# A change to a kernel

A Trainium2 kernel in raw Bass. Each change is traced through the code before it is run; then its result is given, and at the end why.

## The inputs

From the reference program:

~~~python
kernel_name = 'mk_seq_postln_d1_jaxref_r4_957358'
_drawn_inputs = setup_inputs
def setup_inputs(seed: int=0):
    np.random.seed(seed)
    _w = jnp.asarray
    def _L0_attn_setup():
        import jax, jax.numpy as jnp
        import numpy as np
        N_HEAD = 16
        def _rope_cos_sin(T, D):
            half = D // 2
            i = jnp.arange(half, dtype=jnp.float32)
            alpha = 1.0 / 10000.0 ** (2.0 * i / D)
            ang = jnp.arange(T, dtype=jnp.float32)[:, None] * alpha
            return (jnp.cos(ang), jnp.sin(ang))
        def _apply_rope(t, cos, sin):
            half = t.shape[-1] // 2
            xr, xi = (t[..., :half], t[..., half:])
            return jnp.concatenate([xr * cos - xi * sin, xr * sin + xi * cos], axis=-1)
        key = jax.random.key(seed)
        ks = jax.random.split(key, 5)
        B, T, C = (4, 512, 256)
        s = 0.02
        x = jax.random.normal(ks[0], (B, T, C), jnp.float32)
        wq = jax.random.normal(ks[1], (C, C), jnp.float32) * s
        wk = jax.random.normal(ks[2], (C, C), jnp.float32) * s
        wv = jax.random.normal(ks[3], (C, C), jnp.float32) * s
        wp = jax.random.normal(ks[4], (C, C), jnp.float32) * s
        zb = jnp.zeros((C,), jnp.float32)
        return {'x': x, 'wq': wq, 'bq': zb, 'wk': wk, 'bk': zb, 'wv': wv, 'bv': zb, 'wp': wp, 'bp': zb}
    _L0_attn_in = _L0_attn_setup()
    def _L0_ffn_setup():
        import jax, jax.numpy as jnp
        import numpy as np
        TOP_K = 8
        NUM_EXPERTS = 32
        HIDDEN = 256
        EXPERT_DIM = 128
        key = jax.random.key(seed)
        k1, k2, k3, k4 = jax.random.split(key, 4)
        hidden_states = jax.random.normal(k1, (1, 512, HIDDEN), dtype=jnp.float32)
        gate_w = jax.random.normal(k2, (NUM_EXPERTS, HIDDEN), dtype=jnp.float32) * 0.02
        gate_up_w = jax.random.normal(k3, (NUM_EXPERTS, 2 * EXPERT_DIM, HIDDEN), dtype=jnp.float32) * 0.02
        down_w = jax.random.normal(k4, (NUM_EXPERTS, HIDDEN, EXPERT_DIM), dtype=jnp.float32) * 0.02
        return {'hidden_states': hidden_states, 'gate_w': gate_w, 'gate_up_w': gate_up_w, 'down_w': down_w}
    _L0_ffn_in = _L0_ffn_setup()
    _d = {'L0_attn_x': _L0_attn_in['x'], 'L0_attn_wq': _L0_attn_in['wq'], 'L0_attn_bq': _L0_attn_in['bq'], 'L0_attn_wk': _L0_attn_in['wk'], 'L0_attn_bk': _L0_attn_in['bk'], 'L0_attn_wv': _L0_attn_in['wv'], 'L0_attn_bv': _L0_attn_in['bv'], 'L0_attn_wp': _L0_attn_in['wp'], 'L0_attn_bp': _L0_attn_in['bp'], 'L0_ffn_gate_w': _L0_ffn_in['gate_w'], 'L0_ffn_gate_up_w': _L0_ffn_in['gate_up_w'], 'L0_ffn_down_w': _L0_ffn_in['down_w']}
    _x0 = _d['L0_attn_x']
    _d['L0_attn_x'] = jax.random.normal(jax.random.fold_in(jax.random.key(seed), 1), (16, 512, 256), dtype=_x0.dtype)
    del _x0
    return _d
def setup_inputs(seed=0):
    import zlib
    import numpy as np
    out = dict(_drawn_inputs(seed))
    spreads = {'L0_attn_bq': (0.0, 0.8),
     'L0_attn_bk': (0.0, 0.8),
     'L0_attn_bv': (0.0, 0.1),
     'L0_attn_bp': (0.0, 0.1)}
    factors = {'L0_attn_wq': 8.0,
     'L0_attn_wk': 8.0,
     'L0_attn_wv': 4.666,
     'L0_ffn_gate_w': 8.0,
     'L0_ffn_gate_up_w': 8.0,
     'L0_ffn_down_w': 8.0}
    for name, (base, spread) in spreads.items():
        noise = np.random.default_rng([zlib.crc32(name.encode()), seed]).standard_normal(out[name].shape)
        drawn = base * np.exp(spread * noise) if base else spread * noise
        out[name] = jnp.asarray(drawn.astype(out[name].dtype))
    for name, factor in factors.items():
        out[name] = (out[name] * factor).astype(out[name].dtype)
    return out
~~~

## The kernel

This version passes the check below. Parts that the changes do not touch are left out, as marked.

~~~python
from contextlib import ExitStack
import numpy as np
import concourse.bass as bass
import concourse.mybir as mybir
F32 = mybir.dt.float32
BF16 = mybir.dt.bfloat16
F16 = mybir.dt.float16
I32 = mybir.dt.int32
ALU = mybir.AluOpType
ACT = mybir.ActivationFunctionType
AX = mybir.AxisListType
P = 128
B, T, C = 16, 512, 256
H, D = 16, 16
E, F, TOPK = 32, 128, 8
NT = T // P
# ... lines 17 to 23 left out
DV = D + 1
VW = NT * H * DV + D
MUNITS = [(3, h, 1) for h in range(4)] + [(2, h, 1) for h in range(4)] + [(1, 0, 2), (1, 2, 2), (0, 0, 4)]
NM = len(MUNITS)
SLOT_X = (0, 1)
SLOT_Q = (2, 3)
SLOT_V = (5, 6)
SLOT_K = (7, 8)
SLOT_PARTS = ((3, 4, 5, 6), (8, 9, 10, 12))
SLOT_DEN = 4
# ... lines 34 to 41 stand in the diff
SLOT_X1 = (24, 25)
# ... lines 43 to 52 stand in the diff
MSLOT = {at: m for m, at in enumerate(PLACES)}
MHALF = 4
SPLIT, TURN, ROWS_K = (1, 2), (2, 2), 3
PREP_K = 2
BLK = 256
GROUPS = ((0, 8), (8, 13), (13, 16))
NG = len(GROUPS)
GMAX = max(hi - lo for lo, hi in GROUPS)
RS = [(hi - lo) * T + BLK for lo, hi in GROUPS]
NDUMMY = 32
NROW = [E * rs + NDUMMY * BLK for rs in RS]
MB = GMAX * T // BLK
NSLOT = [((hi - lo) * T * TOPK // BLK + E) // 2 for lo, hi in GROUPS]
SLOT0 = [sum(NSLOT[:g]) for g in range(NG + 1)]
S = SLOT0[-1]
LAG = 2
TWO_Y = STEPS
COMBINE = ((SLOT0[1] + 4, SLOT0[2] + 2), (SLOT0[2] + 4, SLOT0[3] + 2), (SLOT0[3] + 4, SLOT0[3] + 16))
NK = COMBINE[-1][1]
NXR = 4
NYG = 12
NACC = 4
NREG = 8
RT = 11
VT = 7
WT = 7
TPARTS = [-(-2 * n // P) for n in NSLOT]
TB = [0]
for parts in TPARTS:
    TB.append(TB[-1] + 13 + 9 * parts)
def plan():
    units_at = {}
    for (lo, hi), (first, last) in zip(GROUPS, COMBINE):
        units = list(range(lo * NT * TOPK, hi * NT * TOPK))
        for k, n in enumerate(units):
# ... lines 88 to 90 left out
GROUP_OF = [g for g in range(NG) for _ in range(NSLOT[g])]
def batch_group(b):
    return [g for g, (lo, hi) in enumerate(GROUPS) if lo <= b < hi][0]
def table_of(i):
    return [g for g, (lo, hi) in enumerate(GROUPS) if hi == i]
def y_bank(n):
    return (6, 7)[n % 2] if n // 2 >= TWO_Y else 7
# ... lines 98 to 109 left out
def odd_plan():
    bank, at = {}, [0]
    def take(i, *job):
        bank[job] = 6 if i >= B else 4 + at[0] % 3
# ... lines 114 to 124 left out
    for m, (k, place) in enumerate(PLACES):
        if k >= MHALF:
            take(0, "max", 1, m)
    for i in range(B + 2):
        for e in range(STEPS):
            g, k = e // LE, e % LE
            end, nxt = 1 <= i <= B, i <= B - 2
            for place in range(3):
                if place == 0 and e == SLOT_TABLE_OUT and table_of(i - 1):
                    take(i, "table", i - 1)
                if place == 1:
                    if e in SLOT_X and nxt:
                        take(i, "x", i + 1, SLOT_X.index(e))
                    if e in SLOT_Q and nxt:
                        take(i, "qk", i + 1, 0, SLOT_Q.index(e))
                    if e in SLOT_K and nxt:
                        take(i, "qk", i + 1, 1, SLOT_K.index(e))
                    if e in SLOT_V and nxt:
                        take(i, "v", i + 1, SLOT_V.index(e))
                    if e in SLOT_PROJECT and end:
                        take(i, "project", i - 1, SLOT_PROJECT.index(e))
                    if e in SLOT_X1 and end:
                        take(i, "x1", i - 1, SLOT_X1.index(e))
                    if e == SLOT_ROUTER and end:
                        take(i, "router", i - 1)
                if place == 2 and e == SLOT_RANK and end:
                    take(i, "rank", i - 1)
                n = max_group(i, e)
                if n is not None:
                    if (k, place) in MSLOT:
                        take(i, "max", n, MSLOT[k, place])
                    if (k, place) == TURN:
# ... lines 157 to 168 left out
def build(nc, x, wq, bq, wk, bk, wv, bv, wp, bp, gate_w, gate_up_w, down_w,
          cos_t, sin_t, ident_h, mask_h, route_h, zeros_h, out, NB=B):
    parts_dram = nc.dram_tensor("qk_parts", [B, 2, H * KS, T], BF16, kind="Internal").ap()
# ... lines 172 to 174 left out
    xsort = [nc.dram_tensor(f"x_sorted{k}", [NROW[k], 2 * C], F16, kind="Internal").ap() for k in range(NG)]
    ysort = [nc.dram_tensor(f"y_sorted{k}", [NROW[k], C], I32, kind="Internal").ap() for k in range(NG)]
    with ExitStack() as ctx:
# ... lines 178 to 200 left out
        before = sb("before", [P, P], BF16)
# ... lines 202 to 204 left out
        tcol, st2 = [tiny[:, 0:6], tiny[:, 40:46]], tiny[:, 6:12]
        mv2, ve2, rs2 = tiny[:, 12:16].rearrange("p (r k) -> p r k", r=2), tiny[:, 16:18], tiny[:, 18:20]
        sm, ve, rs, rinv, rc = tiny[:, 20:24], tiny[:, 24:28], tiny[:, 28:32], tiny[:, 32:34], tiny[:, 34:36]
# ... lines 208 to 210 left out
        route = sb("route", [P, 2 + NG * E + MB])
        jcol, m256 = [route[:, k:k + 1] for k in range(2)], route[:, 2 + NG * E:2 + NG * E + MB]
        base0 = [route[:, 2 + g * E:2 + (g + 1) * E] for g in range(NG)]
# ... lines 214 to 231 left out
        eq = x1T[:, :, :].rearrange("p a t -> p (a t)")
        nbm = eq[:, 0:E * MB].rearrange("p (e m) -> p e m", e=E)
# ... lines 234 to 239 left out
        msk = mk[:, NT:2 * NT, :]
        le = lg
        val = lg2
        pos8 = v8
        base = sb("base", [P, E])
        idx = sb("idx", [P, B, NT * TOPK], I32)
        w8 = sb("w8", [P, B, NT * TOPK])
        cum = [eq[:, at:at + 16 + E] for at in (E * MB, E * MB + 16 + E)]
        nbk = eq[:, E * MB + 2 * (16 + E):E * MB + 2 * (16 + E) + E]
        cnt = lg2[:, 0, :]
        ind = lg2[:, 1, :]
        tab = sb("tab", [3, 2 * S], I32)
        ztab = sb("ztab", [1, NG, E], I32)
# ... lines 253 to 270 left out
        ps = ctx.enter_context(nc.psum_tensor("ps", [P, 8, 512], F32))
# ... lines 272 to 284 left out
        s_p1q = sem("s_p1q"); s_rope = sem("s_rope"); s_pp = sem("s_pp"); s_rot = sem("s_rot"); s_part = sem("s_part"); s_rest = sem("s_rest"); s_spl2 = sem("s_spl2"); s_qkw = sem("s_qkw")
# ... lines 286 to 295 left out
        s_rt = sem("s_rt"); s_le = sem("s_le"); s_rank = sem("s_rank"); s_val = sem("s_val"); s_idx = sem("s_idx"); s_w8 = sem("s_w8")
        s_scat = sem("s_scat"); s_tail = sem("s_tail")
        s_tcomp = sem("s_tcomp"); s_ttr = sem("s_ttr"); s_tab = sem("s_tab")
# ... lines 299 to 303 left out
        s_yc = [sem("s_yc0"), sem("s_yc1")]
        s_ys = [sem("s_ys0"), sem("s_ys1")]
# ... lines 306 to 313 left out
        def wait(eng, s, value):
            if value > 0:
                eng.wait_ge(s, value)
        def has(i, lo, hi):
            return lo <= i <= hi
# ... lines 319 to 331 left out
        def along(v, n):
            return v.rearrange("p (m o) -> p m o", o=1).to_broadcast([P, v.shape[1], n])
        def under(v, m):
            return v.rearrange("p (o n) -> p o n", o=1).to_broadcast([P, m, v.shape[1]])
# ... lines 336 to 338 left out
        class Table:
            def __init__(self, eng, row, top):
                self.eng, self.row, self.top = eng, row, top
                self.regs = [eng.alloc_register(f"block_{row}_{k}") for k in range(NREG)]
                self.values = {}
            def load(self, n):
                g = GROUP_OF[n // 2]
                j = n - 2 * SLOT0[g]
                assert j % NREG == 0
                count = min(NREG, 2 * NSLOT[g] - j)
                if j == 0:
                    wait(self.eng, s_tab, g + 1)
                self.eng.load(self.regs[0:count], tab[self.row:self.row + 1, n:n + count])
                for k in range(count):
                    self.values[n + k] = self.eng.snap(self.regs[k], min_val=0, max_val=self.top[g])
            def __call__(self, n):
                if n not in self.values:
                    self.load(n)
# ... lines 357 to 359 left out
        def _(sp):
            for dst, src in ((ident[:, :], ident_h), (cosT[:, :], cos_t), (sinT[:, :], sin_t)):
                sp.dma_start(dst, src).then_inc(s_cst, 16)
            for dst, src in ((bqc, bq), (bkc, bk)):
                for r in range(2):
                    sp.dma_start(dst[:, r:r + 1], src.rearrange("(h r j o) -> r h j o", h=H, r=2, o=1)[r]).then_inc(s_cst, 16)
            for kc in range(NC):
                sp.dma_start(bvc[:, kc:kc + 1], bv.rearrange("(n p o) -> n p o", p=P, o=1)[kc]).then_inc(s_cst, 16)
            sp.dma_start(bias[:, :], bp.rearrange("(o c) -> o c", o=1).to_broadcast([P, C])).then_inc(s_cst, 16)
# ... lines 369 to 371 left out
            for n, src in enumerate((wq, wk)):
                for r in range(2):
                    sp.dma_start(x1T[:, n, r * C:(r + 1) * C],
                                 src.rearrange("(h r j) c -> r h j c", h=H, r=2)[r]).then_inc(s_wnat, 16)
# ... lines 376 to 380 left out
            for g in range(NG):
                sp.dma_start(xsort[g][E * RS[g]:E * RS[g] + BLK, :].rearrange("(a b) c -> a (b c)", a=16),
                             zeros_h.rearrange("(a b) c -> a (b c)", a=16)).then_inc(s_tail, 16)
            def load_stack(m):
# ... lines 385 to 388 left out
                for n, dst in enumerate((qs, ks)):
                    sp.dma_start(dst[0:KS, r, :, :],
# ... lines 391 to 402 left out
                sp.dma_start(den[:, :], att_dram[b][:, 1, 0, :].rearrange("h (c k) -> h c k", c=P // H)).then_inc(s_dn, 16)
            def reciprocals_out(b):
                wait(sp, s_yr, b + 1)
                sp.dma_start(rec_dram[b], den[:, :]).then_inc(s_rw, 16)
            def reciprocals_in(b):
                wait(sp, s_rw, 16 * (b + 1))
                wait(sp, s_yn, 2 * b)
                wait(sp, s_p1v, 2 * min(b + 3, NB))
                wait(sp, s_p1q, 4 * min(b + 3, NB))
                for c in range(NC):
# ... lines 413 to 419 stand in the diff
            def write_parts(b, n):
                runs = (((0, 3, 0), (3, 2, 0), (5, 1, 0)), ((0, 3, 0), (3, 2, 1), (5, 1, 2)))[n]
                wait(sp, s_pp, 2 * b + n + 1)
                dst = parts_dram[b, n].rearrange("(p r a) t -> r p a t", r=2, a=6)
                for half in range(2):
                    for at, count, part in runs:
                        src = pbuf[:, half, part:part + count, :] if n == 0 else \
                            pbuf[:, half, part:part + 1, :].to_broadcast([P, count, T])
                        sp.dma_start(dst[half][:, at:at + count, :], src).then_inc(s_qkw, 16)
# ... lines 429 to 442 stand in the diff
                g = GROUP_OF[n // 2]
                if n == 2 * SLOT0[g]:
                    wait(sp, s_scat, 512 * GROUPS[g][1])
                    wait(sp, s_tail, 16 * (NG + E * (g + 1)))
                if n == 0:
                    wait(sp, s_st, 64 * NB)
                wait(sp, s_xt, n - NXR + 1)
                src = xsort[g][bass.ds(x_row(n), BLK), :].rearrange("(p m) c -> p m c", m=2)
                sp.dma_start(xnat[:, n % NXR, :, :], src).then_inc(s_xs[n % NXR], 16)
            def block_out(n):
                wait(sp, s_yc[n % 2], n // 2 + 1)
                dst = ysort[GROUP_OF[n // 2]][bass.ds(y_row(n), BLK), :].rearrange("(p m) c -> p m c", m=2)
                sp.dma_start(dst, ysb[:, n % 2, :, :].bitcast(I32)).then_inc(s_ys[n % 2], 16)
            def sum_rows(q):
                b, t = q // NT, q % NT
                if q == 0:
                    wait(sp, s_x1s, 16 * NB)
# ... lines 460 to 467 left out
            def end_of_batch(i, e):
                if e == 0:
                    residual_rows(i - 1)
                if e == SLOT_DEN:
                    denominators_in(i - 1)
                if e == SLOT_REC_OUT:
                    reciprocals_out(i - 1)
                if e == SLOT_REC_IN:
                    reciprocals_in(i - 1)
# ... lines 477 to 485 stand in the diff
            load_stack(1)
            max_rows(0)
            for i in range(NB):
                nxt = has(i, 0, NB - 2)
                for e in range(STEPS):
                    m, k = NQ * i + e // LE, e % LE
                    if k == 0 and m + 2 < NQ * NB:
                        load_stack(m + 2)
                    if k == ROWS_K and m + 1 < NQ * NB:
# ... lines 495 to 503 left out
            for k in range(NK):
                i, e = NB + k // STEPS, k % STEPS
                if i == NB:
# ... lines 507 to 513 left out
                for n in UNITS_AT.get(k - 1, ()):
                    q, c = n // TOPK, n % TOPK
                    if c == TOPK - 1 and q > 0:
                        rows_out(q - 1)
                for n in UNITS_AT.get(k, ()):
                    q, c = n // TOPK, n % TOPK
# ... lines 520 to 528 left out
        def _(pool):
# ... lines 530 to 532 left out
            def rsqrt(b):
                wait(pool, s_ln1, LN * b + LN)
                nc.gpsimd.tensor_scalar(ve[:, :], mv[:, :, 1], 1.0, EPS, ALU.mult, ALU.add).then_inc(s_ve, 1)
# ... lines 536 to 540 left out
            def scatter(b, t):
# ... lines 542 to 545 left out
                for k in range(TOPK):
                    at = idx[:, b, t * TOPK + k:t * TOPK + k + 1]
                    pool.indirect_dma_start(xsort[g][:, :], bass.IndirectOffsetOnAxis(ap=at, axis=0),
                                            xhl[:, t, :], None).then_inc(s_scat, 16)
            def gather(n):
                b, t, k = n // (NT * TOPK), n // TOPK % NT, n % TOPK
                g = batch_group(b)
                if n == 0:
                    wait(pool, s_st, 64 * NB)
                if n == GROUPS[g][0] * NT * TOPK:
# ... lines 556 to 558 left out
                at = idx[:, b, t * TOPK + k:t * TOPK + k + 1]
                pool.indirect_dma_start(yg[:, n % NYG, :].bitcast(I32), None, ysort[g][:, :],
                                        bass.IndirectOffsetOnAxis(ap=at, axis=0)).then_inc(s_yg[n % NYG], 16)
            def last_rsqrt(q):
                r = q % 2
                wait(pool, s_cmb, 4 * q + 4)
                nc.gpsimd.tensor_scalar(ve2[:, r:r + 1], mv2[:, r, 1:2], 1.0, EPS, ALU.mult, ALU.add).then_inc(s_ve2, 1)
# ... lines 566 to 570 left out
            for i in range(NB + 2):
                for e in range(STEPS):
                    if e == 0 and i >= 2:
                        scatter(i - 2, 1)
                    if e == 2 and i + 2 < NB:
                        load_x(i + 2)
                    if e in (5, 10) and i >= 2:
                        scatter(i - 2, (5, 10).index(e) + 2)
                    if e == SLOT_NORM[0] and has(i, 1, NB):
                        rsqrt(i - 1)
                    if e == SLOT_NORM[2] and has(i, 1, NB):
                        store_x1(i - 1)
                    if e == 29 and has(i, 1, NB):
                        scatter(i - 1, 0)
            for n in range(B * NT * TOPK):
                gather(n)
                if n % TOPK == 6 and n >= 2 * TOPK - 2:
                    last_rsqrt(n // TOPK - 1)
            last_rsqrt(B * NT - 1)
        @block.tensor
        def _(pe):
# ... lines 592 to 601 left out
            def xpose4(k, src):
                for n in range(4):
                    last = nc.tensor.transpose(ps[:, k, n * P:(n + 1) * P], src(n), ident[:, :])
# ... lines 605 to 608 left out
            for n, m in enumerate((0, 1)):
                xpose4(n, lambda k: x1T[:, m, (k % 2) * C + (k // 2) * P:(k % 2) * C + (k // 2) * P + P]).then_inc(s_wT, 1)
            for n, nat in enumerate((wv_nat, wp_nat)):
# ... lines 612 to 619 left out
            def prepare(stage, e):
# ... lines 621 to 630 left out
                if stage == 1 and e in (2, 3):
# ... lines 632 to 637 left out
                    src = (mxd, rwide)[e - 2]
                    for j in range(2):
                        last = nc.tensor.transpose(ps[:, k, j * P:(j + 1) * P], src[:, j * P:(j + 1) * P], ident[:, :])
# ... lines 641 to 725 left out
            def rank(b):
                wait(pe, s_rt, RT * b + 2 * NT + 2)
                k = odd.take(s_val, VT * b + 3, "rank", b)
                o = ps[:, k, 0:(NT + 1) * E]
                for n in range(NT + 1):
                    src = mk[:, NT - n:2 * NT + 1 - n, :].rearrange("p t e -> p (t e)")
                    last = mmul(o, (ones if n else before)[:, :], src, start=(n == 0), stop=(n == NT))
                last.then_inc(s_rank, 1)
            def table_transpose(g):
                wait(pe, s_tcomp, TB[g + 1])
                k = odd.take(s_tab, g + 1, "table", GROUPS[g][1])
                for part in range(TPARTS[g]):
                    last = nc.tensor.transpose(ps[0:3, k, part * P:(part + 1) * P], tcol[part][:, 0:3], ident[:, :])
# ... lines 739 to 746 left out
            expert = Table(pe, 0, [E - 1] * NG)
            def block_turn(n):
# ... lines 749 to 756 left out
                for c in range(2 * NC):
                    for m in range(2):
                        last = nc.tensor.transpose(o[:, c * BLK + m * P:c * BLK + (m + 1) * P],
                                                   xnat[:, r, m, c * P:(c + 1) * P], identh[:, :])
                last.then_inc(s_xt, 1)
            def gate_or_up(s, m):
                bank, used, done = ((BANK_G, s_t1, s_g), (BANK_U, s_t2, s_u))[m]
                k = bank[s % 2]
                if s == 0 and m == 0:
                    pe.wait_ge(s_exp, 64 * NB)
# ... lines 767 to 769 left out
                for a in range(2):
# ... lines 771 to 774 left out
                    def weights(w, kc):
                        return w[:, bass.ds(e, 1), kc, m, :].rearrange("p o f -> p (o f)")
                    last = hilo(ps[:, k, a * BLK:(a + 1) * BLK],
# ... lines 778 to 780 left out
            def down(s, a):
# ... lines 782 to 784 left out
                if n == 0:
                    wait(pe, s_yv, NQ * NB)
                elif n == 2 * TWO_Y:
                    wait(pe, *odd.last[k])
                else:
                    last_in_bank = n - 1 if s < TWO_Y else n - 2
                    wait(pe, s_yc[last_in_bank % 2], last_in_bank // 2 + 1)
                d_hi, d_lo = (dn[:, bass.ds(e, 1), p, :].rearrange("p o c -> p (o c)") for p in range(2))
                for m in range(2):
                    o = ps[:, k, m * C:(m + 1) * C]
                    h_hi, h_lo = (h[:, r, a * BLK + m * P:a * BLK + (m + 1) * P] for h in (hh, hl))
# ... lines 796 to 799 left out
            def odd_job(i, e, place):
                end, nxt = has(i, 1, NB), has(i, 0, NB - 2)
                if place == 0 and e == SLOT_TABLE_OUT:
                    for t in table_of(i - 1):
                        table_transpose(t)
                if place == 1:
                    if e in SLOT_X and nxt:
                        p1_transpose(i + 1, SLOT_X.index(e))
                    if e in SLOT_Q and nxt:
                        p1_qk(i + 1, 0, SLOT_Q.index(e))
                    if e in SLOT_K and nxt:
                        p1_qk(i + 1, 1, SLOT_K.index(e))
# ... lines 812 to 873 left out
        def _(act):
# ... lines 875 to 877 left out
            for n, dst in enumerate((wqT, wkT, wvT, wpT)):
                act.wait_ge(s_wT, n + 1)
                actv(dst[:, :, :].rearrange("p a b -> p (a b)"), ps[:, n, :], ACT.Copy).then_inc(s_wev, 1)
# ... lines 881 to 915 left out
            def x1_out(b, kc):
                wait(act, s_gt, b)
                wait(act, s_w8, WT * b)
                for g in table_of(b):
                    wait(act, s_tcomp, TB[g + 1])
                wait(act, s_x1t, 2 * b + kc + 1)
                actv(x1T[:, kc, :], ps[:, odd_bank("x1", b, kc), :], ACT.Copy).then_inc(s_x1T, 1)
            def router_exp(b):
                wait(act, s_rt, RT * b + RT)
                actv(le[:, :, :], lg[:, :, :], ACT.Exp).then_inc(s_le, 1)
# ... lines 926 to 931 left out
            def part_copy(b, n, part):
                at = 2 * b + n
                if part == 0:
                    wait(act, s_rot, 2 * at + 2)
# ... lines 936 to 938 left out
                actv(pbuf[:, :, part, :], qf[:, :, :], ACT.Copy).then_inc(s_part, 1)
            def values(b, v):
# ... lines 941 to 943 left out
                dst = vx[:, at:at + 2 * H * DV].rearrange("p (m h d) -> p m h d", m=2, h=H)
                actv(dst[:, :, :, 0:D], ps[:, odd_bank("v", b, v), :].rearrange("p (m h d) -> p m h d", m=2, h=H),
# ... lines 946 to 968 left out
            expert = Table(act, 0, [E - 1] * NG)
            def block_copy(n):
                if n >= 2 * S:
                    return
                if n == 0:
                    wait(act, s_pv, 4 * NQ * NB)
# ... lines 975 to 977 left out
            def tanh(s):
                wait(act, s_g, s + 1)
                wait(act, s_h, s - 1)
                for a in range(2):
                    actv(hf[:, s % 2, a * BLK:(a + 1) * BLK], ps[:, BANK_G[s % 2], a * BLK:(a + 1) * BLK], ACT.Tanh,
                         scale=mgh[:, bass.ds(expert(2 * s + a), 1)]).then_inc(s_th, 1)
# ... lines 984 to 1002 left out
            for i in range(NB):
                nxt, end = has(i, 0, NB - 2), has(i, 1, NB)
                for e in range(STEPS):
# ... lines 1006 to 1014 left out
                    if e in SLOT_X and nxt:
                        x_out(i + 1, SLOT_X.index(e))
                    if e in SLOT_X1 and end:
                        x1_out(i - 1, SLOT_X1.index(e))
                    if e in SLOT_V and nxt:
                        values(i + 1, SLOT_V.index(e))
                    for n in range(2):
                        if e in SLOT_PARTS[n][1:3] and nxt:
                            part_copy(i + 1, n, SLOT_PARTS[n][1:3].index(e))
# ... lines 1024 to 1031 left out
            attention_out(NB - 1, NQ - 1)
            for n in range(2):
                block_copy(n)
            for k in range(S + LAG):
                i, e = NB + k // STEPS, k % STEPS
# ... lines 1037 to 1044 left out
                if e == SLOT_NORM[2] and i == NB:
                    ln_norm(i - 1)
                if e in SLOT_X1 and i == NB:
                    x1_out(i - 1, SLOT_X1.index(e))
# ... lines 1049 to 1052 left out
                if e == SLOT_SPLIT and i == NB:
                    upper_rows(i - 1)
                if e == SLOT_RANK and i == NB:
                    router_exp(i - 1)
        @block.vector
        def _(dve):
# ... lines 1059 to 1071 left out
            V.tensor_copy(base[:, :], base0[0]).then_inc(s_set, 1)
            for kc in range(NC):
                V.tensor_copy(x1[:, 2 + kc, 0:P], bvc[:, kc:kc + 1].to_broadcast([P, P])).then_inc(s_set, 1)
            dve.wait_ge(s_set, N_SET)
            dve.wait_ge(s_bmm, 1)
            V.tensor_tensor(bias[:, :], bias[:, :], ps[:, BANK_PV, 0:C], ALU.add).then_inc(s_bias, 1)
            def measure(stage, e):
                if stage == 0:
                    r = e % 2
                    dve.wait_ge(s_row[r], 16 * (e // 2 + 1))
                    V.tensor_reduce(mx2[:, r, :], rows_gu(r), axis=AX.X, op=ALU.max,
# ... lines 1083 to 1088 left out
                    V.reciprocal(rcp[:, r, :], mgu[:, e, :]).then_inc(s_sv, 1)
                    V.scalar_tensor_tensor(out=mm[:, e:e + 1], in0=mgu[:, e, 0:1], scalar=4.0, in1=mgu[:, e, 1:2],
                                           op0=ALU.mult, op1=ALU.mult).then_inc(s_mm, 1)
            def prepare(stage, e):
                n = e + E * stage - 1
                if 0 <= n < E:
                    dve.wait_ge(s_shi, n + 1)
                    V.tensor_tensor(gu_lo[:, n].rearrange("p a b f -> p (a b f)"), ps[:, odd_bank("gu", n), :],
                                    gu_hi[:, n].rearrange("p a b f -> p (a b f)"), ALU.subtract).then_inc(s_slo, 1)
# ... lines 1098 to 1101 left out
                if stage == 1 and e == 2:
                    dve.wait_ge(s_fin, 1)
                    V.tensor_reduce(rinv[:, :], ps[:, odd_bank("fin", 0), 0:C].rearrange("p (m f) -> p m f", m=NC), axis=AX.X,
# ... lines 1105 to 1108 left out
                    V.reciprocal(rinv[:, :], rc[:, :]).then_inc(s_mid, 1)
                    dve.wait_ge(s_mid, 3)
                    V.tensor_copy(rwide.rearrange("p (m f) -> p m f", m=NC), along(rinv[:, :], P)).then_inc(s_mid, 1)
                    V.tensor_scalar(mgh[:, :], mgu[:, :, 0], 0.5, None, ALU.mult).then_inc(s_mid, 1)
                n = e - 4
                if stage == 1 and 0 <= n < E // 2:
                    dve.wait_ge(s_rb, 1)
                    if n == 0:
                        V.reciprocal(rcb[:, :], rinvb).then_inc(s_rcb, 1)
                    if n >= 2:
                        dve.wait_ge(s_dlo, n - 1)
                    V.tensor_tensor(scaled(n % 2), products(2 * n, 2), under(rinvb, 2), ALU.mult).then_inc(s_dsc, 1)
                n = e - 5
                if stage == 1 and 0 <= n < E // 2:
                    dve.wait_ge(s_dhi, n + 1)
                    V.tensor_tensor(dn[:, 2 * n:2 * n + 2, 1, :], scaled(n % 2), dn[:, 2 * n:2 * n + 2, 0, :],
                                    ALU.subtract).then_inc(s_dlo, 1)
            def rope(b, n, half):
                wait(dve, s_pp, 2 * b + n)
# ... lines 1128 to 1131 left out
                for dst, tab_ in ((qf[:, half, :], cosT), (ynum[:, 1 - half, :], sinT)):
                    V.scalar_tensor_tensor(out=dst, in0=ps[:, odd_bank("qk", b, n, half), :], scalar=bias[:, half:half + 1], in1=tab_[:, :],
                                           op0=ALU.add, op1=ALU.mult).then_inc(s_rope, 1)
            def rotate(b, n):
                wait(dve, s_rope, 8 * b + 4 * n + 4)
                V.tensor_tensor(qf[:, 0, :], qf[:, 0, :], ynum[:, 0, :], ALU.subtract).then_inc(s_rot, 1)
                V.tensor_tensor(qf[:, 1, :], qf[:, 1, :], ynum[:, 1, :], ALU.add).then_inc(s_rot, 1)
            def rest(b, n):
                at = 2 * b + n
                wait(dve, s_rot, 2 * at + 2)
                wait(dve, s_part, 2 * at + 1)
                V.tensor_tensor(qf[:, :, :], qf[:, :, :], pbuf[:, :, 0, :], ALU.subtract).then_inc(s_rest, 1)
            def last_part(b, n):
# ... lines 1145 to 1147 left out
                V.tensor_tensor(pbuf[:, :, 2, :], qf[:, :, :], pbuf[:, :, 1, :], ALU.subtract).then_inc(s_pp, 1)
            def reduce_unit(at, m):
# ... lines 1150 to 1152 left out
                V.tensor_reduce(mn[:, tt, h0:h0 + nh],
                                ps[:, odd_bank("max", at, m), 0:nh * n].rearrange("p (a n) -> p a n", a=nh),
                                axis=AX.X, op=ALU.max, negate=True).then_inc(s_red, 1)
            def split_max(m):
# ... lines 1157 to 1161 left out
                V.tensor_tensor(mr[:, :, :], mn[:, :, :], mp[:, :, 0, :], ALU.subtract).then_inc(s_spl2, 1)
# ... lines 1163 to 1165 left out
                V.tensor_tensor(mp[:, :, 2, :], mr[:, :, :], mp[:, :, 1, :], ALU.subtract).then_inc(s_spl, 1)
# ... lines 1167 to 1169 left out
            def router_choice(b, part):
                at = RT * b
                if part == 0:
# ... lines 1173 to 1179 left out
            def router_mask(b):
# ... lines 1181 to 1183 left out
                V.tensor_tensor(msk, lg2[:, :, :], lg[:, :, :], ALU.not_equal).then_inc(s_rt, 1)
                V.tensor_tensor(lg[:, :, :], lg[:, :, :], along(v8[:, :, 0], E), ALU.subtract).then_inc(s_rt, 1)
            def rank_in(b):
                wait(dve, s_rank, b + 1)
                wait(dve, s_tcomp, TB[len([1 for lo, hi in GROUPS if hi <= b])])
                at = VT * b
                k = ps[:, odd_bank("rank", b), 0:(NT + 1) * E].rearrange("p (t e) -> p t e", t=NT + 1)
                V.tensor_tensor(val[:, :, :], k[:, 0:NT, :], under(base[:, :], NT), ALU.add).then_inc(s_val, 1)
                wait(dve, s_val, at + 1)
                V.tensor_tensor(val[:, :, :], val[:, :, :], msk, ALU.mult).then_inc(s_val, 1)
                V.tensor_tensor(base[:, :], base[:, :], k[:, NT, :], ALU.add).then_inc(s_val, 1)
                wait(dve, s_val, at + 2)
                for t in range(NT):
                    V.max(pos8[:, t, :], val[:, t, :]).then_inc(s_val, 1)
# ... lines 1198 to 1255 stand in the diff
            def ln_add(b, v):
                wait(dve, s_prj, 2 * b + v + 1)
                if v == 0:
                    wait(dve, s_xr, 16 * (b + 1))
                part = x1[:, 2 * v:2 * v + 2, :].rearrange("p n c -> p (n c)")
                V.tensor_tensor(part, part, ps[:, odd_bank("project", b, v), :], ALU.add).then_inc(s_ln1, 1)
            def ln_stats(b, v):
                tiles = range(2 * v, 2 * v + 2)
                wait(dve, s_ln1, LN * b + 2)
                for t in tiles:
# ... lines 1266 to 1269 left out
            def mean_column(b):
                wait(dve, s_rs1, b + 1)
                wait(dve, s_x1, NT * b)
                V.scalar_tensor_tensor(out=nb[:, :], in0=mv[:, :, 0], scalar=-1.0, in1=rs[:, :],
                                       op0=ALU.mult, op1=ALU.mult).then_inc(s_nb, 1)
            def lower_rows(b):
                wait(dve, s_hi, b + 1)
                V.tensor_tensor(xhl[:, :, C:2 * C], x1[:, :, :], xhl[:, :, 0:C], ALU.subtract).then_inc(s_lo, 1)
            def gated(s):
                wait(dve, s_th, 2 * s + 2)
                V.scalar_tensor_tensor(out=hf[:, s % 2, :], in0=hf[:, s % 2, :], scalar=1.0, in1=ps[:, BANK_G[s % 2], :],
                                       op0=ALU.add, op1=ALU.mult).then_inc(s_t1, 1)
            def times_up(s):
                wait(dve, s_u, s + 1)
                wait(dve, s_t1, s + 1)
                V.scalar_tensor_tensor(out=hf[:, s % 2, :], in0=hf[:, s % 2, :], scalar=0.125, in1=ps[:, BANK_U[s % 2], :],
                                       op0=ALU.mult, op1=ALU.mult).then_inc(s_t2, 1)
            def lower(s):
                wait(dve, s_hh, s + 1)
                wait(dve, s_d, 2 * (s - 1))
                V.tensor_tensor(hl[:, s % 2, :], hf[:, s % 2, :], hh[:, s % 2, :], ALU.subtract).then_inc(s_h, 1)
# ... lines 1291 to 1296 left out
            def combine(n):
                q, k, b = n // TOPK, n % TOPK, n // (NT * TOPK)
                a = acc[:, q % NACC, :]
                w = w8[:, b, n % (NT * TOPK):n % (NT * TOPK) + 1]
                if n == 0:
                    wait(dve, s_st, 64 * NB)
                    wait(dve, s_w8, WT * NB)
                wait(dve, s_yg[n % NYG], 16 * (n // NYG + 1))
                if k == 0:
                    wait(dve, s_os[q % NACC], 16 * (q // NACC))
                    V.tensor_scalar(a, yg[:, n % NYG, :], w, None, ALU.mult).then_inc(s_use, 1)
                else:
                    wait(dve, s_use, n)
                    V.scalar_tensor_tensor(out=a, in0=yg[:, n % NYG, :], scalar=w, in1=a,
                                           op0=ALU.mult, op1=ALU.add).then_inc(s_use, 1)
                if k == TOPK - 1:
# ... lines 1313 to 1315 left out
            def last_stats(q):
                a, at = acc[:, q % NACC, :], 4 * q
                wait(dve, s_use, TOPK * (q + 1))
                V.tensor_tensor(a, a, rcb[:, :], ALU.mult).then_inc(s_cmb, 1)
                wait(dve, s_cmb, at + 1)
                wait(dve, s_x1r[q % 2], 16 * (q // 2 + 1))
                V.tensor_tensor(a, a, x1r[:, q % 2, :], ALU.add).then_inc(s_cmb, 1)
# ... lines 1323 to 1326 left out
            def last_norm(q):
                a, r = acc[:, q % NACC, :], q % 2
                wait(dve, s_rs2, q + 1)
                V.tensor_scalar(a, a, mv2[:, r, 0:1], rs2[:, r:r + 1], ALU.subtract, ALU.mult).then_inc(s_nrm, 1)
            def reciprocals(b):
                wait(dve, s_dn, 16 * (b + 1))
                V.reciprocal(den[:, :], den[:, :]).then_inc(s_yr, 1)
            def divide(b, c):
                wait(dve, s_yd, 64 * (b + 1))
                V.tensor_tensor(ynum[:, c, :], ynum[:, c, :], xTden[:, c, :], ALU.mult).then_inc(s_yn, 1)
            def odd_job(i, e, place):
                end, nxt = has(i, 1, NB), has(i, 0, NB - 2)
                if place == 0 and e == SLOT_TABLE_OUT:
                    for t in table_of(i - 1):
                        table_out(t)
                if place == 1:
                    if e in SLOT_Q and nxt:
                        rope(i + 1, 0, SLOT_Q.index(e))
                    if e in SLOT_K and nxt:
                        rope(i + 1, 1, SLOT_K.index(e))
                    if e in SLOT_PROJECT and end:
                        ln_add(i - 1, SLOT_PROJECT.index(e))
                    if e == SLOT_ROUTER and end:
                        router_in(i - 1)
                if place == 2 and e == SLOT_RANK and end:
                    rank_in(i - 1)
                k, n = e % LE, max_group(i, e)
                if n is not None:
                    if (k, place) in MSLOT:
                        reduce_unit(n, MSLOT[k, place])
                    if (k, place) == SPLIT:
# ... lines 1358 to 1367 left out
            for m, (k, place) in enumerate(PLACES):
                if k >= MHALF:
                    reduce_unit(1, m)
            def end_of_batch(i, e):
                if e == SLOT_RECIP:
                    reciprocals(i - 1)
                if e == SLOT_DIVIDE:
                    for c in range(NC):
                        divide(i - 1, c)
                if e in SLOT_STATS:
                    ln_stats(i - 1, SLOT_STATS.index(e))
                if e == SLOT_NORM[1]:
                    mean_column(i - 1)
                if e in (SLOT_ROUTER, SLOT_ROUTER + 1):
                    router_choice(i - 1, e - SLOT_ROUTER)
# ... lines 1383 to 1393 stand in the diff
                        odd_job(i, e, place)
                    for n in range(2):
                        if i < NB - 1:
                            if e == SLOT_PARTS[n][0]:
                                rotate(i + 1, n)
                            if e == SLOT_PARTS[n][1]:
                                rest(i + 1, n)
                            if e == SLOT_PARTS[n][2]:
# ... lines 1402 to 1407 stand in the diff
                        prepare(*prep_step(i, e - 1))
            for k in range(NK):
                i, e = NB + k // STEPS, k % STEPS
                units = UNITS_AT.get(k, [])
                half = len(units) // 2
                odd_job(i, e, 0)
                if 1 <= k <= S:
                    lower(k - 1)
                for n in units[:half]:
                    combine(n)
                if k < S:
                    gated(k)
                odd_job(i, e, 1)
                for n in units[half:]:
                    combine(n)
                if k < S:
                    times_up(k)
# ... lines 1425 to 1430 stand in the diff
def tables():
    i = np.arange(HALF, dtype=np.float32)
    alpha = (np.float32(1.0) / np.power(np.float32(10000.0), np.float32(2.0) * i / np.float32(D))).astype(np.float32)
    ang = np.arange(T, dtype=np.float32)[:, None] * alpha
    rows = np.tile(ang.T, (H, 1))
    cos_t, sin_t = np.cos(rows).astype(np.float32), np.sin(rows).astype(np.float32)
    r = np.arange(P)
    above = np.where(r[None, :] > r[:, None], np.float32(NEG), np.float32(0))
    route = np.concatenate([r[:, None], r[:, None] + P] + [np.tile(np.arange(E) * rs + 1, (P, 1)) for rs in RS] +
                           [np.tile(np.arange(MB) * BLK, (P, 1))], 1)
    return {"cos_t": cos_t, "sin_t": sin_t, "ident_h": np.eye(P, dtype=np.float32),
            "mask_h": np.ascontiguousarray(np.stack([above, above.T])),
            "route_h": np.ascontiguousarray(route.astype(np.float32)),
            "zeros_h": np.zeros((BLK, 2 * C), np.float16)}
# ... lines 1445 to 1457 left out
~~~

## The check

Each version is built for the chip and then run in the instruction-level simulator with its race detector on. The run must end, and the outputs must be finite and agree with the reference within bounds. A version can fail by a data race, a semaphore race, a deadlock, NaN or inf, wrong values, a read of memory that it has not written, or a refusal by the build. The simulator fills memory that was never written with NaN and refuses most reads of bytes that still belong to an earlier tile.

## Change 1, to the kernel above

~~~diff
--- before.py
+++ after.py
@@ -34,8 +34,8 @@
 SLOT_RECIP = 6
 SLOT_REC_OUT = 7
 SLOT_REC_IN = 10
-SLOT_NUM = 14
-SLOT_DIVIDE = 17
+SLOT_NUM = 11
+SLOT_DIVIDE = 16
 SLOT_PROJECT = (18, 19)
 SLOT_STATS = (19, 20)
 SLOT_NORM = (20, 21, 22)
@@ -43,10 +43,11 @@
 SLOT_SPLIT = 26
 SLOT_ROUTER = 26
 SLOT_RANK = 28
-SLOT_WEIGHTS = (29, 30)
-SLOT_TABLE = 31
-SLOT_TABLE_OUT = 1
-SLOT_TAILS = 3
+SLOT_WEIGHTS = 29
+SLOT_MATCH = (10, 11, 18)
+SLOT_TABLE = 19
+SLOT_TABLE_OUT = 25
+SLOT_TAILS = 27
 STEPS = 32
 LE = STEPS // NQ
 PLACES = [(4, 0), (4, 2), (5, 0), (5, 2), (6, 0), (6, 2), (7, 0), (7, 2), (0, 0), (0, 2), (1, 0)]
@@ -413,7 +414,7 @@
                     src = rec_dram[b][8 * c:8 * c + 8, :].rearrange("h (o t) -> h o t", o=1).to_broadcast([8, D, T])
                     sp.dma_start(xTden[:, c, :], src).then_inc(s_yd, 16)
             def numerators_in(b):
-                wait(sp, s_pp, 2 * min(b + 3, NB))
+                wait(sp, s_rot, 4 * min(b + 3, NB))
                 wait(sp, s_prj, 2 * b)
                 for c in range(NC):
                     sp.dma_start(ynum[:, c, :], att_dram[b][8 * c:8 * c + 8, 0]).then_inc(s_yd, 16)
@@ -429,14 +430,14 @@
             x_row = Table(sp, 1, [E * rs for rs in RS])
             y_row = Table(sp, 2, [n - BLK for n in NROW])
             tail_regs = [sp.alloc_register(f"tail_{k}") for k in range(NREG)]
-            def clear_tails(g):
-                wait(sp, s_tab, g + 1)
-                for e in range(E):
-                    if e % NREG == 0:
-                        sp.load(tail_regs, ztab[0:1, g, e:e + NREG])
-                    row = sp.snap(tail_regs[e % NREG], min_val=0, max_val=NROW[g] - BLK)
-                    sp.dma_start(xsort[g][bass.ds(row, BLK), :].rearrange("(a b) c -> a (b c)", a=16),
-                                 zeros_h.rearrange("(a b) c -> a (b c)", a=16)).then_inc(s_tail, 16)
+            def clear_tail(g, e):
+                if e == 0:
+                    wait(sp, s_tab, g + 1)
+                if e % NREG == 0:
+                    sp.load(tail_regs, ztab[0:1, g, e:e + NREG])
+                row = sp.snap(tail_regs[e % NREG], min_val=0, max_val=NROW[g] - BLK)
+                sp.dma_start(xsort[g][bass.ds(row, BLK), :].rearrange("(a b) c -> a (b c)", a=16),
+                             zeros_h.rearrange("(a b) c -> a (b c)", a=16)).then_inc(s_tail, 16)
             def block_in(n):
                 if n >= 2 * S:
                     return
@@ -477,9 +478,10 @@
                 if e == SLOT_NUM:
                     numerators_in(i - 1)
             def tails(i, e):
-                if e == SLOT_TAILS:
-                    for g in table_of(i - 1):
-                        clear_tails(g)
+                at = i * STEPS + e
+                for g, (lo, hi) in enumerate(GROUPS):
+                    if 0 <= at - (hi + 1) * STEPS - SLOT_TAILS < E:
+                        clear_tail(g, at - (hi + 1) * STEPS - SLOT_TAILS)
             write_parts(0, 0)
             write_parts(0, 1)
             load_stack(0)
@@ -1198,58 +1200,64 @@
                 wait(dve, s_val, at + VT)
                 V.tensor_scalar(idx[:, b, :], pos8[:, :, :].rearrange("p t k -> p (t k)"), -1.0, None,
                                 ALU.add).then_inc(s_idx, 1)
-            def router_weights(b, part):
-                n = [WT * b + 4 * part]
+            def router_weights(b):
+                n = [WT * b]
                 def step(ins):
                     n[0] += 1
                     ins.then_inc(s_w8, 1)
                     wait(dve, s_w8, n[0])
+                wait(dve, s_le, b + 1)
+                step(V.tensor_tensor(le[:, :, :], le[:, :, :], msk, ALU.mult))
+                step(V.tensor_reduce(sm[:, :], le[:, :, :], axis=AX.X, op=ALU.add))
+                step(V.reciprocal(sm[:, :], sm[:, :]))
+                step(V.tensor_tensor(le[:, :, :], le[:, :, :], along(sm[:, :], E), ALU.mult))
+            def router_match(b, part):
+                def each_k(v):
+                    return v.rearrange("p t (o e) -> p t o e", o=1).to_broadcast([P, NT, TOPK, E])
+                here = eq.rearrange("p (t k e) -> p t k e", t=NT, k=TOPK)
+                place = pos8[:, :, :].rearrange("p t (k o) -> p t k o", o=1).to_broadcast([P, NT, TOPK, E])
+                wait(dve, s_w8, WT * b + 4 + part)
                 if part == 0:
-                    wait(dve, s_le, b + 1)
-                    step(V.tensor_tensor(le[:, :, :], le[:, :, :], msk, ALU.mult))
-                    step(V.tensor_reduce(sm[:, :], le[:, :, :], axis=AX.X, op=ALU.add))
-                    step(V.reciprocal(sm[:, :], sm[:, :]))
-                    step(V.tensor_tensor(le[:, :, :], le[:, :, :], along(sm[:, :], E), ALU.mult))
+                    V.tensor_tensor(here, each_k(val[:, :, :]), place, ALU.is_equal).then_inc(s_w8, 1)
+                elif part == 1:
+                    V.tensor_tensor(here, here, each_k(le[:, :, :]), ALU.mult).then_inc(s_w8, 1)
                 else:
-                    def each_k(v):
-                        return v.rearrange("p t (o e) -> p t o e", o=1).to_broadcast([P, NT, TOPK, E])
-                    here = eq.rearrange("p (t k e) -> p t k e", t=NT, k=TOPK)
-                    place = pos8[:, :, :].rearrange("p t (k o) -> p t k o", o=1).to_broadcast([P, NT, TOPK, E])
-                    step(V.tensor_tensor(here, each_k(val[:, :, :]), place, ALU.is_equal))
-                    step(V.tensor_tensor(here, here, each_k(le[:, :, :]), ALU.mult))
-                    step(V.tensor_reduce(w8[:, b, :], eq.rearrange("p (k e) -> p k e", e=E), axis=AX.X, op=ALU.add))
-            def block_table(g):
-                n = [TB[g]]
+                    V.tensor_reduce(w8[:, b, :], eq.rearrange("p (k e) -> p k e", e=E), axis=AX.X, op=ALU.add).then_inc(s_w8, 1)
+            def block_table(g, part):
+                n = [TB[g] + (0, 6, 11, 20)[part] if part < 4 else TB[g + 1]]
                 def step(ins):
                     n[0] += 1
                     ins.then_inc(s_tcomp, 1)
                     wait(dve, s_tcomp, n[0])
-                b = GROUPS[g][1] - 1
-                wait(dve, s_val, VT * (b + 1))
-                wait(dve, s_w8, WT * (b + 1))
-                step(V.tensor_tensor(cnt, base[:, :], base0[g], ALU.subtract))
-                step(V.tensor_tensor(nbm, along(cnt, MB), under(m256, E), ALU.is_gt))
-                step(V.tensor_reduce(nbk, nbm, axis=AX.X, op=ALU.add))
-                for c in cum:
-                    step(V.memset(c[:, 0:16], 0.0))
-                step(V.tensor_copy(cum[0][:, 16:], nbk))
-                for k in range(5):
-                    src, dst = cum[k % 2], cum[1 - k % 2]
-                    step(V.tensor_tensor(dst[:, 16:], src[:, 16:], src[:, 16 - 2 ** k:16 + E - 2 ** k], ALU.add))
-                for part in range(TPARTS[g]):
-                    col = tcol[part]
-                    step(V.tensor_scalar(ind, cum[1][:, 16:], jcol[part], None, ALU.is_le))
+                if part == 0:
+                    b = GROUPS[g][1] - 1
+                    wait(dve, s_val, VT * (b + 1))
+                    wait(dve, s_w8, WT * (b + 1))
+                    step(V.tensor_tensor(cnt, base[:, :], base0[g], ALU.subtract))
+                    step(V.tensor_tensor(nbm, along(cnt, MB), under(m256, E), ALU.is_gt))
+                    step(V.tensor_reduce(nbk, nbm, axis=AX.X, op=ALU.add))
+                    for c in cum:
+                        step(V.memset(c[:, 0:16], 0.0))
+                    step(V.tensor_copy(cum[0][:, 16:], nbk))
+                elif part == 1:
+                    for k in range(5):
+                        src, dst = cum[k % 2], cum[1 - k % 2]
+                        step(V.tensor_tensor(dst[:, 16:], src[:, 16:], src[:, 16 - 2 ** k:16 + E - 2 ** k], ALU.add))
+                elif part - 2 < TPARTS[g]:
+                    col = tcol[part - 2]
+                    step(V.tensor_scalar(ind, cum[1][:, 16:], jcol[part - 2], None, ALU.is_le))
                     step(V.tensor_reduce(col[:, 3:4], ind, axis=AX.X, op=ALU.add))
                     step(V.tensor_tensor(cum[0][:, 16:], ind, nbk, ALU.mult))
                     step(V.tensor_reduce(col[:, 4:5], cum[0][:, 16:], axis=AX.X, op=ALU.add))
-                    step(V.tensor_tensor(col[:, 5:6], jcol[part], col[:, 4:5], ALU.subtract))
+                    step(V.tensor_tensor(col[:, 5:6], jcol[part - 2], col[:, 4:5], ALU.subtract))
                     step(V.tensor_scalar(col[:, 4:5], col[:, 3:4], float(RS[g]), None, ALU.mult))
                     step(V.scalar_tensor_tensor(out=col[:, 2:3], in0=col[:, 5:6], scalar=float(BLK), in1=col[:, 4:5],
                                                 op0=ALU.mult, op1=ALU.add))
                     step(V.tensor_scalar(col[:, 1:2], col[:, 2:3], float(E * RS[g]), None, ALU.min))
                     step(V.tensor_scalar(col[:, 0:1], col[:, 3:4], float(E - 1), None, ALU.min))
-                step(V.tensor_scalar(ztab[0:1, g, :], base[0:1, :], -1.0, None, ALU.add))
-                step(V.tensor_copy(base[:, :], base0[min(g + 1, NG - 1)]))
+                    if part - 1 == TPARTS[g]:
+                        step(V.tensor_scalar(ztab[0:1, g, :], base[0:1, :], -1.0, None, ALU.add))
+                        step(V.tensor_copy(base[:, :], base0[min(g + 1, NG - 1)]))
             def table_out(g):
                 wait(dve, s_ttr, g + 1)
                 V.tensor_copy(tab[:, 2 * SLOT0[g]:2 * SLOT0[g + 1]], ps[0:3, odd_bank("table", GROUPS[g][1]), 0:2 * NSLOT[g]]).then_inc(s_tab, 1)
@@ -1383,11 +1391,14 @@
                 if e == SLOT_ROUTER + 1:
                     lower_rows(i - 1)
                     router_mask(i - 1)
-                if e in SLOT_WEIGHTS:
-                    router_weights(i - 1, SLOT_WEIGHTS.index(e))
-                if e == SLOT_TABLE:
-                    for t in table_of(i):
-                        block_table(t)
+                if e == SLOT_WEIGHTS:
+                    router_weights(i - 1)
+            def end_of_routing(i, e):
+                if e in SLOT_MATCH:
+                    router_match(i - 2, SLOT_MATCH.index(e))
+                if 0 <= e - SLOT_TABLE < 4:
+                    for t in table_of(i - 1):
+                        block_table(t, e - SLOT_TABLE)
             for i in range(NB):
                 for e in range(STEPS):
                     for place in range(3):
@@ -1402,6 +1413,8 @@
                                 last_part(i + 1, n)
                     if i > 0:
                         end_of_batch(i, e)
+                    if i > 1:
+                        end_of_routing(i, e)
                     if prep_step(i, e):
                         measure(*prep_step(i, e))
                     if e > 0 and prep_step(i, e - 1):
@@ -1425,6 +1438,8 @@
                 odd_job(i, e, 2)
                 if i == NB:
                     end_of_batch(i, e)
+                if i <= NB + 1:
+                    end_of_routing(i, e)
                 if 0 <= k - LAG < S:
                     rows_copy(2 * (k - LAG) + 1)
             last_norm(B * NT - 1)
~~~

### Trace

1. Inventory, hunk by hunk.
 - Constants: `SLOT_NUM` 14→11, `SLOT_DIVIDE` 17→16, `SLOT_WEIGHTS` becomes 29, `SLOT_MATCH` is new, `SLOT_TABLE` 31→19, `SLOT_TABLE_OUT` 1→25, `SLOT_TAILS` 3→27.
 - `numerators_in`: the wait moves from `s_pp` to `s_rot`; buffer `ynum`.
 - `clear_tail(g, e)`: one DMA per call; `s_tab`, `s_tail`, `tail_regs`, `xsort`.
 - `tails`: spread over 32 places from step hi+1, e 27.
 - `router_weights` is split; `router_match` has three parts; `s_w8`, `eq` (over `x1T`), `val`, `pos8`, `le`, `w8`.
 - `block_table(g, part)`: four parts; `s_tcomp`, `lg2`, `eq`, `base`, `tcol`, `ztab`.
 - Vector loops: `end_of_routing` runs for i > 1, and in the tail loop for i <= NB + 1.

2. Does `numerators_in` overwrite `ynum` while rope still uses it? At step i, b = i-1 and the wait is `s_rot` >= 4*min(i+2, 16). `rotate` increments twice per (b, n), so four per batch. `rotate(i+1, 1)` runs at e 8 and gives 4*(i+2), ahead of e 11. The readers of `ynum` among rope's steps are the two instructions of `rotate`; `rest` and `last_part` use `qf` and `pbuf`. At i = 1 the value is 12, at i = 14 it is 64, at i = 16 it is 64. The lost `s_pp` protected nothing else in `ynum`. Closed by the two `.then_inc(s_rot, 1)`.

3. Can `divide` at e 16 run before its data? It waits for `s_yd` >= 64*(b+1), the full sum of two reciprocal and two numerator DMAs at 16 each. Projection is still at 18 and 19. Closed.

4. `router_match` counts. `router_weights` takes four steps: 7b+1 to 7b+4. Part 0 waits for 7b+4, part 1 for 7b+5, part 2 for 7b+6, and the last reaches 7b+7 = WT*(b+1). For b = 0: 4, 5, 6, then 7. For b = 15: 109, 110, 111, then 112. The counts agree with `WT = 7`.

5. Are the scratch buffers still alive one step later? `router_match(i-2, ...)` runs at e 10, 11, 18 of step i. `lg`, `lg2` and `v8` are next rewritten for batch i-1 from `SLOT_ROUTER = 26`. `eq` lies over `x1T`, which ACT rewrites in `x1_out(i-1)` at 24 and 25 after `wait(act, s_w8, WT * b)` with b = i-1, which includes batch i-2. Its earlier reader, the router product of batch i-2, was consumed at step i-1. Closed by that `s_w8` wait.

6. `block_table` counts. NSLOT = 80, 56, 40, so TPARTS = 2, 1, 1 and the totals are 31, 22, 22. Part 0 has 3+2+1 = 6 steps, part 1 has 5 (11), part 2 has 9 (20). Group 0: part 3 adds 9+2, giving 31. Groups 1 and 2: part 2 has the two extra steps, giving 22, and part 3 does nothing. The offsets (0, 6, 11, 20) match.
 Group 0 runs at step 9, e 19 to 22, before `x1_out(8)` waits for TB[1] and before `rank_in(8)` at e 28 uses the new `base`. `cnt` and `ind` overwrite `lg2` after match part 0 at e 10 read it. These close.

7. Tails. Group 1: step 14 e 27 to step 15 e 26. Group 2: step 17 e 27 to step 18 e 26. `table_out` at e 25 precedes e 27, so `s_tab` can be met. The last tail is at k = 90, long before slot 136, the first of group 2. The calls of `tails` in the tail loop stand in left-out lines, so whether step 18 is covered is not decided here.

8. The table's PSUM bank. `SLOT_TABLE_OUT` places `take(i, "table", i - 1)`. `bank[job] = 6 if i >= B else 4 + at[0] % 3`. Group 0 (step 9) and group 1 (step 14) have i < 16 and use banks 4 to 6, before any expert product. Group 2 has i = 17, so bank 6. Its time was k = 33, place 0; it is now k = 32 + 25 = 57, place 0.
 Question: who else uses bank 6 at k = 57? `y_bank(n)` returns `(6, 7)[n % 2] if n // 2 >= TWO_Y else 7`, and `TWO_Y = STEPS` = 32, unchanged. From slot 32 on, even blocks of `down` go to bank 6. The handover is `elif n == 2 * TWO_Y: wait(pe, *odd.last[k])`, once, at n = 64. With the old placement the group 2 table at k = 33 preceded that handover: the last transition of bank 6 waited for the table to be read. Now the table arrives 24 places later.

9. Does anything order the new use? `rows_copy(2 * (k - LAG) + 1)` shows slot k-2 being evacuated at trip k, and `lower(k - 1)` makes `h` of slot k-1 available at k. So around k = 57 bank 6 holds the results of n = 110 (slot 55), evacuated around that same trip.
 `table_transpose(2)` has `wait(pe, s_tcomp, TB[3])`, met by Vector at k = 51 to 54, and `odd.take`, which concerns the bank's earlier odd job, such as rank. The printed function has no wait on `s_yc[0]`. For n = 110, PE's own wait was `last_in_bank = n - 2` = 108. Only the wait of n = 112 names the copy of 110, and that product belongs to the next slot. So the transpose writes `ps[0:3, 6, 0:128]` with nothing ordering it against the copy that reads n = 110 from bank 6.
 The Trainium skill's PSUM page says that a TensorE write and a ScalarE or VectorE access in one bank and quadrant at once collide even at different addresses; here partitions 0 to 2 and the columns overlap as well.

10. Other side of the same place. `table_out(2)` reads bank 6 after `s_ttr`. The next even `down` waits for `s_yc` of its predecessor, not for `s_tab` = 3, since `down` consults `odd.last` only at n = 64. Any ordering there would come only from a later `s_h` of Vector. The left-out body of `odd.take` could hide a wait, but its arguments here are `s_tab`, its value and the job; they do not name the y copies.
 Could it hang instead? If `odd.last` already named the table at n = 64, PE would wait on itself. `odd.take(...)` receives its completion pair in issue order, which indicates that the record is filled as jobs are taken; at n = 64 it then holds an earlier job.

11. Weighing. The `eq`, `lg2`, `base` and `ynum` moves close by named waits. The unseen `tails` call could leave a late deadlock, but only at slot 136. The bank 6 overlap at k = 57 comes earlier and follows from printed constants: the job moved past `TWO_Y = 32` while its bank and the one-time handover did not. Wrong values would also follow, but the unordered PE write against the evacuation of bank 6 should be reported first. The forecast is a data race in PSUM bank 6.

Verdict before the run: it fails with a data race (chance of passing: 6 in 100).

### Result

The version failed with a data race.

~~~text
PsumBankConflict: PSUM bank conflict (core 0): PE WRITE(ps) and the earlier Activation READ(ps) both use PSUM bank 6, partitions 0-31, and nothing orders them: the earlier instruction is Activation instruction #2054 and engine PE is only synchronized with Activation instructions through #2049.
Prior Instruction I-52098 : ACT Activation wait:S[s_ys0]>=864 out=[dt.float32@work_set:[[1536, 128], [1, 512]]] in=[dt.float32@ps_set+3072:[[4096, 128], [1, 512]], 0, 1, 0] func=ActivationFunctionType.Copy  update:S[s_yc0]++1
Current Instruction I-29094 :  PE Matmult wait:S[s_val]>=108 out=[dt.float32@ps_set+3072:[[4096, 3], [1, 128]]] in=[dt.float32@ident_set:[[128, 128], [1, 128]], dt.float32@tiny_set:[[48, 128], [1, 3]]] start_tensor_calc=True stop_tensor_calc=True is_transpose=True tile_size=(128, 32) tile_position=(0, 0)  update:S[s_ttr]++1
~~~

## Trying a fix

Steps 8 to 10 found it: PE I-29094, updating s_ttr, waits only for s_val >= 108, while ACT I-52098, updating s_yc0, reads bank 6; PE knows Activation only through #2049. The handover at TWO_Y must follow group 2's table, which also covers the later down.

~~~diff
--- before.py
+++ after.py
@@ -68,5 +68,5 @@
 S = SLOT0[-1]
 LAG = 2
-TWO_Y = STEPS
+TWO_Y = STEPS + SLOT_TABLE_OUT
 COMBINE = ((SLOT0[1] + 4, SLOT0[2] + 2), (SLOT0[2] + 4, SLOT0[3] + 2), (SLOT0[3] + 4, SLOT0[3] + 16))
 NK = COMBINE[-1][1]
~~~

TWO_Y becomes 57. Blocks below 114 use bank 7 with the existing n - 1 waits, so bank 6 is free at k = 57. Block 114 needs h of slot 57, made at k = 58, and odd.last[6] should then be the table's (s_tab, 3). Block 115 waits for 113, the last block in bank 7. Slots 32 to 56 gain tighter waits, in the order slots below 32 already use. The main remaining risk is the unseen tails call for step 18, which could deadlock slot 136. Chance of passing: 83 in 100.

The patched version passed the check.

The pass confirms the move of the handover; the patched version was not run on a chip. It cures the fault, giving up two alternating banks for y blocks in slots 32 to 56. The forecast's `odd.last[6]` rests on left-out lines of `odd.take`, as "should" admits.

## Why change 1 failed

By the Trainium skill's PSUM page, two engines in one bank and quadrant must be ordered: overlapping accesses raise `PSUM_COLLISION` and mostly spoil the read, and here the columns overlap too. Before the change the table job at k = 33 preceded the handover of `elif n == 2 * TWO_Y`, which waited for it. A chip is exposed to harm whenever they meet; not run.

The trace in hindsight. The real cause was reached. Steps 8 and 9 decided it.

Step 9 picks the wrong pair in "bank 6 holds the results of n = 110 (slot 55)". The read's wait on `s_ys0`, 864 = 16·54, points to block 108, slot 54, though the wait's own line is left out. PE would wait for that copy in `down` of n = 110, which had not yet been issued.

The message confirms step 9's reading of `odd.take`. Step 10's view of `odd.last` was a guess; the failing run did reach the table without a hang. In the patched version n = 114 is the block that takes the one-time wait on `odd.last`, so step 10's second hazard closes if that record then names the table. The pass also settles, for the simulator, step 7's doubt about left-out `tails` calls.

To carry over. When a job moves later in a static schedule, check whether its PSUM bank has meanwhile passed to another user through a one-time handover, and whether the job waits for that user's last evacuation.
